# A change to a kernel

A Trainium2 kernel in raw Bass. Each change is traced through the code before it is run; then its result is given, and at the end why.

## The inputs

From the reference program:

~~~python
kernel_name = 'mk_flamingo_gated_d1_seqx_r8_6fd95e'
~~~

The reference program's inputs, by name, type and shape:

~~~text
x: float32 [32, 56, 256]
ctx_1024: float32 [32, 1500, 128]
mask_BxS2_bf1: bool [32, 1500]
g_xattn: float32 [1]
g_ffn: float32 [1]
L0_xattn_Wq: float32 [256, 2048]
L0_xattn_Wk: float32 [128, 1024]
L0_xattn_Wv: float32 [128, 1024]
L0_xattn_Wo: float32 [2048, 256]
L0_ffn_gate_w: float32 [8, 256]
L0_ffn_router_bias: float32 [8]
L0_ffn_W1: float32 [8, 256, 176]
L0_ffn_W3: float32 [8, 256, 176]
L0_ffn_W2: float32 [8, 176, 256]
L0_ffn_sw1: float32 [352, 256]
L0_ffn_sw3: float32 [352, 256]
L0_ffn_sw2: float32 [256, 352]
~~~

## The kernel

This version passes the check below. Parts that the changes do not touch are left out, as marked.

~~~python
from contextlib import ExitStack
import concourse.bass as bass
from concourse import mybir
F32, F16, BF16, U8 = mybir.dt.float32, mybir.dt.float16, mybir.dt.bfloat16, mybir.dt.uint8
ACT = mybir.ActivationFunctionType
ALU = mybir.AluOpType
AX = mybir.AxisListType
B, T, D = 32, 56, 256
S, DV = 1500, 128
H, KV, DH = 16, 8, 128
E, TOPK, INTER, NSH = 8, 2, 176, 352
NC = 12
SP = S // NC
Q = H * T
NQ = Q // 128
HALF = Q // 2
NSEG, SEG = 3, S // 3
GB = 8
G = B // GB
GT = GB * T
NT, TT = 4, GT // 4
KD = D // 128
HID = E * INTER + NSH
NH = -(-HID // 128)
HLAST = HID - (NH - 1) * 128
VC = DV + 1
EPS = 1e-5
MASKED = -1e30
WS = 64.0
NS = 256.0
LOW = 32
NPB = 4
LAG = 3
SEG_SLOTS = [(3,), (0, 2, 3), (1,), (0,), (0,), (0, 2, 3), (0, 2, 3), (0, 2, 3), (0, 2, 3), (0, 2), (), ()]
OUT_SLOTS, MAX_SLOT, ROW_SLOTS = ((3, 2), (4, 2)), (10, 0), ((10, 3), (11, 0))
N_SEG = NQ * NSEG
N_M, N_O = N_SEG + 1 + len(ROW_SLOTS), len(OUT_SLOTS)
def turn_plan(has_next, has_last):
    plan, n = [[[] for _ in range(4)] for _ in range(NC)], 0
    for k in range(NC):
        for slot in SEG_SLOTS[k] if has_next else ():
            plan[k][slot].append(("seg", n))
            n += 1
    assert n == (N_SEG if has_next else 0)
    if has_next:
        plan[MAX_SLOT[0]][MAX_SLOT[1]].append(("max", 0))
        for j, (k, slot) in enumerate(ROW_SLOTS):
            plan[k][slot].append(("row", j))
    if has_last:
        for j, (k, slot) in enumerate(OUT_SLOTS):
            plan[k][slot].append(("out", j))
    return plan
def build(nc, x, ctx, ctxT, mask, maskT, g_xattn, g_ffn, wqT, wkT, wvT, wo, gateT, rbias, w1, w3, w2, ident, blocks,
          expand, before, low, out):
    with ExitStack() as stack:
        def sb(name, shape, dt):
            return stack.enter_context(nc.sbuf_tensor(name, shape, dt))
        def ps(name, shape, dt):
            return stack.enter_context(nc.psum_tensor(name, shape, dt))
        def sem(name):
            return stack.enter_context(nc.semaphore(name))
        sc_ps = [ps(f"sc_ps{i}", [128, 2, 512], F32) for i in range(2)]
        o_ps = ps("o_ps", [128, 3, 512], F32)
        a_ps = ps("a_ps", [128, 512], F32)
        m_hl = [sb(f"m_{p}", [128, KD, H, 128], F16) for p in ("hi", "lo")]
        n_hl = [sb(f"n_{p}", [128, H, D], F16) for p in ("hi", "lo")]
        w1_hl = [sb(f"w1_{p}", [128, KD, NH * 128], F16) for p in ("hi", "lo")]
        w3_hl = [sb(f"w3_{p}", [128, KD, NH * 128], F16) for p in ("hi", "lo")]
        w2_hl = [sb(f"w2_{p}", [128, NH, D], F16) for p in ("hi", "lo")]
        gate_sb = sb("gate_sb", [128, KD, E], F32)
        bias_sb = sb("bias_sb", [128, E], F32)
        id_sb = sb("id_sb", [128, 128], F32)
# ... lines 73 to 75 left out
        gates_in = sb("gates_in", [128, 2], F32)
        gates_th = sb("gates_th", [128, 2], F32)
        gates = sb("gates", [128, 2], F32)
        nothing = sb("nothing", [128, 4], F32)
        low_rows = sb("low_rows", [64, 1], F32)
        q_all = sb("q_all", [128, GB, 2, Q], F16)
        q_st = sb("q_st", [128, 2, 2, Q], F16)
# ... lines 83 to 87 left out
        cv = [keys[:, u, 2 * S:].rearrange("p (c n) -> p c n", c=NC) for u in range(2)]
        mask_n = sb("mask_n", [128, NC], U8)
        mask_b = sb("mask_b", [128, S], BF16)
        mask_c = sb("mask_c", [128, 2, NC], F32)
        spread_w = sb("spread_w", [128, 128], BF16)
        shift_m = sb("shift_m", [128, Q], BF16)
        shift_b = sb("shift_b", [128, 2, Q], F32)
        p_f = sb("p_f", [128, 2, Q], F32)
        p_hl = sb("p_hl", [128, NPB, 2, Q], F16)
        h_hl = p_hl
        s_f = p_f[:, 0, :].rearrange("p (u n) -> p u n", u=2)
        v_f = p_f[:, 1, :].rearrange("p (u n) -> p u n", u=2)
        max_junk = sb("max_junk", [128, SEG], BF16)
        maxes = sb("maxes", [128, NQ, NSEG], F32)
        neg_max = sb("neg_max", [128, NQ], F32)
        neg_pad = sb("neg_pad", [128, 128], F32)
        max_hi = sb("max_hi", [64, 128], BF16)
        max_rest = sb("max_rest", [64, 128], F32)
        den = sb("den", [128, NQ], F32)
        rden = sb("rden", [128, NQ], F32)
        o_f = sb("o_f", [128, NQ, DV], F32)
        xg = sb("xg", [128, NT, D], F32)
        xn = sb("xn", [128, NT, D], F32)
        xt_f = o_f[:, :, :].rearrange("p j d -> p (j d)").rearrange("p (k n) -> p k n", k=KD)
        xt_hl = [sb(f"xt_{p}", [128, KD, GT], F16) for p in ("hi", "lo")]
        proj_t = xt_f
        stats = sb("stats", [128, NT, 6], F32)
# ... lines 115 to 118 left out
        r_exp = sb("r_exp", [128, NT, E], F32)
# ... lines 120 to 127 left out
        g_pad = sb("g_pad", [128, NT, 128], F32)
        g_hi = sb("g_hi", [64, GT], F16)
        g_t = sb("g_t", [128, GT], F16)
# ... lines 131 to 147 left out
        mask_ready = sem("mask_ready")
# ... lines 149 to 157 left out
        a_full = sem("a_full")
        a_used = sem("a_used")
        neg_ready = sem("neg_ready")
        shift_ready = sem("shift_ready")
        o_ready = sem("o_ready")
        ot_hi = sem("ot_hi")
        dve_m = sem("dve_m")
        dve_o = sem("dve_o")
# ... lines 166 to 185 left out
        g_ready = sem("g_ready")
# ... lines 187 to 203 left out
        N_CONSTS = 9
        N_ZERO = 8
        N_MIX = 2 * H
# ... lines 207 to 210 left out
        def mix_ps(n):
            b = banks[n % 4][:, 0:2 * 128]
            return b.rearrange("p (k n) -> p k n", k=KD) if n < H else b
        def turns_before(g, i):
            return g * ((N_M + N_O) * GB) + (i * (N_M + N_O) + (N_M if isinstance(i, int) and i == 0 else N_M - N_O))
        STEPS_M = 2
        SPLIT_CT_AT, SPLIT_C_AT = 0, 4
        def m_of(b):
            return b * STEPS_M
        def body_loop(eng, per_batch):
            def run(g):
                half = g * (GB // 2)
                per_batch(g, 0, 0, half, True, False)
                with eng.Fori(0, (GB - 2) // 2) as r:
                    per_batch(g, r * 2 + 1, 1, half + r, False, False)
                    per_batch(g, r * 2 + 2, 0, half + r + 1, False, False)
                per_batch(g, GB - 1, 1, half + (GB // 2 - 1), False, True)
            return run
# ... lines 229 to 251 left out
            def batch(g, i, u, v, first, last):
                b = g * GB + i
                sp.wait_ge(split_done, b * 2 + 1)
                sp.dma_start(ct_f[:, :], ctxT[bass.ds(b, 1)].rearrange("b d s -> (b d) s")).then_inc(ctx_in, 16)
                sp.dma_start(mask_u8[:, :], maskT[bass.ds(b, 1), :].rearrange("b s -> (b s)").partition_broadcast(128)
                             ).then_inc(ctx_in, 16)
                sp.dma_start(mask_n[0:SP, :], mask[bass.ds(b, 1), :].rearrange("b (p c) -> (b p) c", c=NC)
                             ).then_inc(ctx_in, 16)
                sp.dma_start(c_f[0:SP, :, :], ctx[bass.ds(b, 1)].rearrange("b (p c) d -> (b p) c d", c=NC)
                             ).then_inc(ctx_in, 16)
                sp.wait_ge(q_ready, g * H + H)
                if not first:
                    sp.wait_ge(scored, b * NC - NC + 1)
                sp.dma_start(q_st[:, u, :, :], q_all[:, bass.ds(i, 1), :, :].rearrange("p b u q -> p (b u) q")
                             ).then_inc(staged[u], 16)
# ... lines 267 to 286 left out
            def split_ct(b, u):
                pool.wait_ge(ct_hi_ready, b + 1)
                nc.gpsimd.tensor_tensor(ct[u][1], ct_f[:, :], ct[u][0], ALU.subtract).then_inc(split_done, 1)
            def split_c(b, u):
                pool.wait_ge(c_hi_ready, b + 1)
                nc.gpsimd.tensor_tensor(cv[u][0:SP, :, VC:], c_f[0:SP, :, :], cv[u][0:SP, :, 0:DV], ALU.subtract
                                        ).then_inc(split_done, 1)
            def batch(g, i, u, v, first, last):
                b = g * GB + i
                for k in range(NC):
                    pool.wait_ge(p_f_ready, b * NC + k + 1)
                    nc.gpsimd.tensor_tensor(p_hl[0:SP, k % NPB, 1, :], p_f[0:SP, k % 2, :], p_hl[0:SP, k % NPB, 0, :],
                                            ALU.subtract).then_inc(p_ready, 1)
                    if not last and k == SPLIT_CT_AT:
                        split_ct(b + 1, 1 - u)
                    if not last and k == SPLIT_C_AT + 1:
                        split_c(b + 1, 1 - u)
# ... lines 304 to 309 left out
        def _(act):
# ... lines 311 to 323 left out
            def layer_norm(n):
                act.wait_ge(ln_step, n * 3 + 3)
                nc.scalar.activation(sd[0:TT, :], var_eps[0:TT, :], ACT.Sqrt).then_inc(ln_sd, 1)
                for k in range(KD):
                    act.wait_ge(xt_full, n * KD + k + 1)
                    nc.scalar.activation(xt_f[:, k, :], o_ps[:, k, 0:GT], ACT.Copy)
                    nc.scalar.activation(xt_hl[0][:, k, :], o_ps[:, k, 0:GT], ACT.Copy).then_inc(xt_hi_ready, 1)
            def split_ct(b, u, first):
                act.wait_ge(ctx_in, b * 64 + 64)
                if not first:
                    act.wait_ge(scored, b * NC - NC + 1)
                nc.scalar.activation(ct[u][0], ct_f[:, :], ACT.Copy).then_inc(ct_hi_ready, 1)
            def split_c(b, u, first):
                if not first:
                    act.wait_ge(summed, b * NC - NC)
                nc.scalar.activation(cv[u][0:SP, :, 0:DV], c_f[0:SP, :, :], ACT.Copy).then_inc(c_hi_ready, 1)
            def masks(b, u):
                act.wait_ge(neg_ready, b + 1)
                nc.scalar.activation(mask_b[:, :], mask_u8[:, :], ACT.Copy, scale=-MASKED, bias=MASKED
                                     )
                nc.scalar.activation(mask_c[0:SP, u, :], mask_n[0:SP, :], ACT.Copy, scale=-MASKED, bias=MASKED
                                     ).then_inc(mask_ready, 1)
            def row_turn(b, u, j, turn):
                act.wait_ge(a_full, turn)
                nc.scalar.activation(shift_b[:, u, j * HALF:(j + 1) * HALF], a_ps[:, 0:HALF], ACT.Copy
                                     ).then_inc(a_used, 1)
            def out_turn(b, j, i_last):
                lo, hi = (0, 512) if j == 0 else (512, Q)
                act.wait_ge(a_full, i_last)
                nc.scalar.activation(q_all[:, bass.ds(b[1], 1), 0, lo:hi].rearrange("p b q -> p (b q)"),
                                     a_ps[:, 0:hi - lo], ACT.Copy).then_inc(ot_hi, 1)
            def batch(g, i, u, v, first, last):
                b = g * GB + i
                plan = turn_plan(not last, not first)
                turn, base = [0], turns_before(g, i)
                def fill(k, slots):
                    for kind, j in sum([plan[k][slot] for slot in slots], []):
                        turn[0] += 1
                        if kind == "out":
                            out_turn((b, i - 1), j, base + turn[0])
                        if kind == "row":
                            row_turn(b + 1, 1 - u, j, base + turn[0])
                for k in range(NC):
                    n = b * NC + k
                    fill(k, (0, 1))
                    if k == SPLIT_CT_AT and not last:
                        split_ct(b + 1, 1 - u, first)
                    act.wait_ge(shifted, n + 1)
                    if not (first and k < NPB):
                        act.wait_ge(summed, n - NPB + 1)
                    scores = sc_ps[k % 2][0:SP, :, 0:HALF]
                    nc.scalar.activation(p_hl[0:SP, k % NPB, 0, :].rearrange("p (a n) -> p a n", a=2), scores,
                                         ACT.Exp).then_inc(p_hi_ready, 1)
                    if not (first and k < 2):
                        act.wait_ge(p_ready, n - 1)
                    nc.scalar.activation(p_f[0:SP, k % 2, :].rearrange("p (a n) -> p a n", a=2), scores,
                                         ACT.Exp).then_inc(p_f_ready, 1)
                    fill(k, (2, 3))
                    if k == SPLIT_CT_AT and not last:
                        masks(b + 1, 1 - u)
                    if k == SPLIT_C_AT and not last:
                        split_c(b + 1, 1 - u, first)
            run = body_loop(act, batch)
            with act.Fori(0, G) as g:
# ... lines 388 to 397 left out
                split_ct(b0, 0, True)
                masks(b0, 0)
                split_c(b0, 0, True)
                for j in range(2):
                    row_turn(b0, 0, j, g * ((N_M + N_O) * GB) + N_SEG + 2 + j)
                run(g)
                for j in range(N_O):
                    out_turn((b0 + GB - 1, GB - 1), j, g * ((N_M + N_O) * GB) + (N_M + N_O) * GB - N_O + j + 1)
                for k in range(KD):
                    act.wait_ge(proj_full, g * KD + k + 1)
                    nc.scalar.activation(proj_t[:, k, :], banks[k][:, 0:GT], ACT.Copy).then_inc(proj_copied, 1)
                layer_norm(g * 2 + 1)
                act.wait_ge(logits_full, g + 1)
                nc.scalar.activation(r_exp[0:TT, :, :].rearrange("p t e -> p (t e)"), a_ps[0:TT, 0:NT * E], ACT.Exp,
                                     scale=-1.0).then_inc(r_exp_ready, 1)
                for j in range(NH):
                    act.wait_ge(h_full, g * NH + j + 1)
# ... lines 415 to 423 left out
        def _(dve):
            dve.sem_inc(neg_ready, 1)
            nc.vector.memset(shift_m[:, :], 0.0).then_inc(zeroed_dve, 1)
            nc.vector.memset(neg_pad[:, :], 0.0).then_inc(zeroed_dve, 1)
            nc.vector.memset(nothing[:, 1:3], 0.0)
            nc.vector.memset(g_pad[:, :, :], 0.0).then_inc(zeroed_dve, 1)
            dve.wait_ge(zeroed_dve, 3)
            nc.vector.memset(g_pad[:, :, E:E + 1], 1.0).then_inc(zeroed_dve, 1)
# ... lines 432 to 447 left out
            dve.wait_ge(gates_ready, 2)
            dve.wait_ge(zeroed_dve, 4)
            dve.wait_ge(consts_in, 16 * N_CONSTS)
            def carry_wait():
                nc.vector.tensor_copy(nothing[:, 1:2], nothing[:, 2:3])
            def layer_norm(n):
                for t in range(NT):
                    s = nc.vector.bn_stats(stats[0:TT, t, :], xg[0:TT, t, :])
                s.then_inc(ln_step, 1)
                dve.wait_ge(ln_step, n * 3 + 1)
                carry_wait()
                for t in range(NT):
                    s = nc.vector.bn_aggr(mv[0:TT, t, :], stats[0:TT, t, :])
                s.then_inc(ln_step, 1)
                dve.wait_ge(ln_step, n * 3 + 2)
                nc.vector.tensor_scalar(var_eps[0:TT, :], mv[0:TT, :, 1], EPS, None, ALU.add).then_inc(ln_step, 1)
                dve.wait_ge(ln_sd, n + 1)
                nc.vector.reciprocal(rstd[0:TT, :], sd[0:TT, :]).then_inc(ln_rstd, 1)
                dve.wait_ge(ln_rstd, n + 1)
                for t in range(NT):
                    nc.vector.tensor_scalar(xn[0:TT, t, :], xg[0:TT, t, :], mv[0:TT, t, 0:1], rstd[0:TT, t:t + 1],
                                            ALU.subtract, ALU.mult).then_inc(xn_ready, 1)
                for k in range(KD):
                    dve.wait_ge(xt_hi_ready, n * KD + k + 1)
                    nc.vector.tensor_tensor(xt_hl[1][:, k, :], o_ps[:, k, 0:GT], xt_hl[0][:, k, :], ALU.subtract
                                            ).then_inc(xt_ready, 1)
            def seg(b, u, n, turn):
                dve.wait_ge(a_full, turn)
                if n == 0:
                    dve.wait_ge(mask_ready, b + 1)
                carry_wait()
                j, s = n // NSEG, n % NSEG
                nc.vector.tensor_tensor_reduce(max_junk[:, :], a_ps[:, 0:SEG], mask_b[:, s * SEG:(s + 1) * SEG],
                                               1.0, -3e38, ALU.add, ALU.max, maxes[:, j, s:s + 1]
                                               ).then_inc(a_used, 1)
                return j, s
            def negate(b, turn):
                dve.wait_ge(a_used, turn)
                nc.vector.tensor_reduce(neg_max[:, :], maxes[:, :, :], AX.X, ALU.max, negate=True).then_inc(dve_m, 1)
                dve.wait_ge(dve_m, m_of(b) + 1)
                for at in (0, LOW):
                    s = nc.vector.tensor_scalar(neg_pad[:, at:at + NQ], neg_max[:, :], 1e28, None, ALU.min)
                s.then_inc(neg_ready, 1)
            def shift(b, turn):
                dve.wait_ge(a_full, turn)
                nc.vector.tensor_copy(max_hi[:, :], a_ps[0:64, 0:128]).then_inc(dve_m, 1)
                dve.wait_ge(dve_m, m_of(b) + 2)
                nc.vector.scalar_tensor_tensor(max_rest[:, :], max_hi[:, :], low_rows[:, 0:1], a_ps[0:64, 0:128],
                                               ALU.mult, ALU.add).then_inc(a_used, 1)
                dve.wait_ge(a_used, turn)
                nc.vector.tensor_tensor(shift_m[0:64, :].rearrange("p (j n) -> p j n", j=NQ), blocks_sb[:, :, :],
                                        max_rest[:, :].unsqueeze(1).broadcast_to([64, NQ, 128]), ALU.mult
                                        ).then_inc(shift_ready, 1)
            def normalise(b):
                dve.wait_ge(summed, b * NC + NC)
                six = o_ps[:, 0:2, 0:3 * VC].rearrange("p a (j n) -> p a j n", j=3)
                one = o_ps[:, 2, 0:VC]
                nc.vector.tensor_scalar(den[:, 0:6].rearrange("p (a j) -> p a j", a=2), six[:, :, :, DV], 1e-30, None,
                                        ALU.max)
                nc.vector.tensor_scalar(den[:, 6:7], one[:, DV:VC], 1e-30, None, ALU.max).then_inc(dve_o, 1)
                dve.wait_ge(dve_o, b * 2 + 1)
                nc.vector.reciprocal(rden[:, :], den[:, :]).then_inc(dve_o, 1)
                dve.wait_ge(dve_o, b * 2 + 2)
                for a in range(2):
                    nc.vector.tensor_tensor(o_f[:, 3 * a:3 * a + 3, :], six[:, a, :, 0:DV],
                                            rden[:, 3 * a:3 * a + 3].unsqueeze(2).broadcast_to([128, 3, DV]), ALU.mult)
                nc.vector.tensor_scalar(o_f[:, 6, :], one[:, 0:DV], rden[:, 6:7], None, ALU.mult).then_inc(o_ready, 1)
            def out_turn(b, i, j):
                lo, hi = (0, 512) if j == 0 else (512, Q)
                dve.wait_ge(ot_hi, b * N_O + j + 1)
                nc.vector.tensor_tensor(q_all[:, bass.ds(i, 1), 1, lo:hi].rearrange("p b q -> p (b q)"),
                                        a_ps[:, 0:hi - lo],
                                        q_all[:, bass.ds(i, 1), 0, lo:hi].rearrange("p b q -> p (b q)"),
                                        ALU.subtract).then_inc(a_used, 1)
            def add_shift(b, k, u, turns):
                dve.wait_ge(scored, b * NC + k + 2)
                if k == 0:
                    dve.wait_ge(a_used, turns)
                halves = sc_ps[k % 2][0:SP, :, 0:HALF]
                nc.vector.scalar_tensor_tensor(halves, halves, mask_c[0:SP, u, k:k + 1],
                                               shift_b[0:SP, u, :].rearrange("p (a n) -> p a n", a=2),
                                               ALU.add, ALU.add).then_inc(shifted, 1)
            def take(kind, j, g, i, u, turn):
                b = g * GB + i
                if kind == "seg":
                    seg(b + 1, 1 - u, j, turn)
                    if j == N_SEG - 1:
                        negate(b + 1, turn)
                elif kind == "max":
                    shift(b + 1, turn)
                elif kind == "out":
                    out_turn(b - 1, i - 1, j)
            def batch(g, i, u, v, first, last):
                b = g * GB + i
                plan = turn_plan(not last, not first)
                turn, base = 0, turns_before(g, i)
                for k in range(NC):
                    for slot in range(4):
                        if slot == 1:
                            if k == LAG - 1 and not first:
                                normalise(b - 1)
                            add_shift(b, k, u, base)
                        for kind, j in plan[k][slot]:
                            turn += 1
                            take(kind, j, g, i, u, base + turn)
            run = body_loop(dve, batch)
            with dve.Fori(0, G) as g:
                dve.wait_ge(x_in, g * 16 + 16)
# ... lines 556 to 561 left out
                                                   q_all[:, :, 0, at], ALU.mult, ALU.subtract).then_inc(q_ready, 1)
                b0 = g * GB
                turn0 = g * ((N_M + N_O) * GB)
                for n in range(N_SEG):
                    seg(b0, 0, n, turn0 + n + 1)
                negate(b0, turn0 + N_SEG)
                shift(b0, turn0 + N_SEG + 1)
                run(g)
                normalise(b0 + GB - 1)
                for j in range(N_O):
                    out_turn(b0 + GB - 1, GB - 1, j)
                for t in range(NT):
                    if t == 0:
                        dve.wait_ge(proj_back, g * KD + KD)
# ... lines 576 to 610 left out
                                                w_rec[0:TT, :].unsqueeze(2).broadcast_to([TT, NT, E]), ALU.mult)
                s.then_inc(gate_ready, 1)
                dve.wait_ge(g_full, g + 1)
                nc.vector.tensor_copy(g_hi[:, :], a_ps[0:64, 0:GT]).then_inc(g_ready, 1)
                dve.wait_ge(g_ready, g * 2 + 1)
                nc.vector.scalar_tensor_tensor(g_t[0:64, :], g_hi[:, :], low_rows[:, 0:1], a_ps[0:64, 0:GT],
                                               ALU.mult, ALU.add).then_inc(g_ready, 1)
                for j in range(NH):
                    n = g * NH + j
# ... lines 620 to 631 left out
                                            ALU.subtract).then_inc(h_ready, 1)
                dve.wait_ge(h_used, g * NH + NH)
                for t in range(NT):
                    acc = (o_ps[0:TT, 2, :] if t < 2 else a_ps[0:TT, :])[:, (t % 2) * D:(t % 2 + 1) * D]
                    nc.vector.scalar_tensor_tensor(xg[0:TT, t, :], acc, gates[0:TT, 1:2], xg[0:TT, t, :],
                                                   ALU.mult, ALU.add).then_inc(y_ready, 1)
        @block.tensor
        def _(pe):
            def product(outs, lhs, rhs, first=True, last=True, **kw):
                mm = None
                for n, (a, c) in enumerate(((0, 0), (0, 1), (1, 0))):
                    mm = nc.tensor.matmul(outs, lhs[a], rhs[c], start=first and n == 0, stop=last and n == 2, **kw)
                return mm
# ... lines 645 to 662 left out
            def layer_norm(n):
                pe.wait_ge(xn_ready, n * NT + NT)
                for k in range(KD):
                    for t in range(NT):
                        mm = nc.tensor.transpose(o_ps[:, k, t * TT:(t + 1) * TT], xn[0:TT, t, k * 128:(k + 1) * 128],
                                                 id_sb[0:TT, 0:TT])
                    mm.then_inc(xt_full, 1)
                pe.wait_ge(xt_ready, n * KD + KD)
            def take(kind, j, g, i, u, v, turn, turn_free=True):
                b = g * GB + i
                if turn_free:
                    pe.wait_ge(a_used, turn - 1)
                if kind == "seg":
                    if j == 0:
                        pe.wait_ge(ct_hi_ready, b + 2)
                        pe.wait_ge(staged[1 - u], (v + u + 1) * 16)
                    t, s = j // NSEG, j % NSEG
                    mm = nc.tensor.matmul(a_ps[:, 0:SEG], q_st[:, 1 - u, 0, t * 128:(t + 1) * 128],
                                          ct[1 - u][0][:, s * SEG:(s + 1) * SEG], start=True, stop=True)
                elif kind == "row":
                    if j == 0:
                        pe.wait_ge(shift_ready, b + 2)
                    mm = nc.tensor.matmul(a_ps[:, 0:HALF], spread_w[:, :], shift_m[:, j * HALF:(j + 1) * HALF],
                                          start=True, stop=True)
                elif kind == "max":
                    pe.wait_ge(neg_ready, b + 3)
                    mm = nc.tensor.transpose(a_ps[:, 0:128], neg_pad[:, :], id_sb[:, :])
                else:
                    if j == 0:
                        pe.wait_ge(o_ready, b)
                    for t in (range(0, 4) if j == 0 else range(4, NQ)):
                        mm = nc.tensor.transpose(a_ps[:, (t % 4) * 128:(t % 4 + 1) * 128], o_f[:, t, :], id_sb[:, :])
                mm.then_inc(a_full, 1)
            def scores(b, k, u, v, first, slot0):
                n = b * NC + k
                if not (first and k < 2):
                    pe.wait_ge(p_f_ready, n - 1)
                if k == 0:
                    pe.wait_ge(split_done, b * 2 + 2)
                keys_k = slice(k * SP, (k + 1) * SP)
                for n_pass, (kp, qp) in enumerate(((0, 0), (0, 1), (1, 0))):
                    for a in range(2):
                        mm = nc.tensor.matmul(sc_ps[k % 2][0:SP, a, 0:HALF], ct[u][kp][:, keys_k],
                                              q_st[:, u, qp, a * HALF:(a + 1) * HALF], start=n_pass == 0, stop=n_pass == 2)
                    if n_pass == 0:
                        slot0()
                mm.then_inc(scored, 1)
            def weighted(b, k, u, first, slot2):
                pe.wait_ge(p_ready, b * NC + k + 1)
                if k == 0:
                    pe.wait_ge(split_done, b * 2 + 3)
                    if not first:
                        pe.wait_ge(o_ready, b)
                hi, lo = p_hl[0:SP, k % NPB, 0, :], p_hl[0:SP, k % NPB, 1, :]
                for t in range(NQ):
                    q = slice(t * 128, (t + 1) * 128)
                    to = o_ps[:, t // 3, (t % 3) * VC:(t % 3 + 1) * VC]
                    for n, (p, c, w) in enumerate(((hi, 0, VC), (hi, VC, DV), (lo, 0, VC))):
                        mm = nc.tensor.matmul(to[:, 0:w], p[:, q], cv[u][0:SP, k, c:c + w],
                                              start=k == 0 and t % 3 == 0 and n == 0, stop=k == NC - 1 and n == 2,
                                              skip_group_check=True)
                    if t == 3:
                        slot2()
                mm.then_inc(summed, 1)
            def batch(g, i, u, v, first, last):
                b = g * GB + i
                plan = turn_plan(not last, not first)
                base = turns_before(g, i)
                before = [0]
                def fill(k, slot):
                    for kind, j in plan[k][slot]:
                        before[0] += 1
                        take(kind, j, g, i, u, v, base + before[0])
                for k in range(NC):
                    if k == LAG - 1 and not first:
                        weighted(b - 1, NC - 1, 1 - u, False, lambda: None)
                    scores(b, k, u, v, first, lambda: fill(k, 0))
                    fill(k, 1)
                    if k >= LAG:
                        weighted(b, k - LAG, u, first, lambda: fill(k, 2))
                    elif k < LAG - 1 and not first:
                        weighted(b - 1, NC - LAG + k, 1 - u, False, lambda: fill(k, 2))
                    else:
                        fill(k, 2)
                    fill(k, 3)
            run = body_loop(pe, batch)
            with pe.Fori(0, G) as g:
# ... lines 750 to 757 left out
                b0 = g * GB
                turn0 = g * ((N_M + N_O) * GB)
                pe.wait_ge(q_ready, g * H + H)
                for n, (kind, j) in enumerate([("seg", j) for j in range(N_SEG)] + [("max", 0), ("row", 0), ("row", 1)]):
                    take(kind, j, g, -1, 1, g * (GB // 2) - 1, turn0 + n + 1, n > 0)
                run(g)
                for k in range(NC - LAG, NC):
                    weighted(b0 + GB - 1, k, 1, False, lambda: None)
                for j in range(N_O):
                    take("out", j, g, GB, 0, 0, turn0 + (N_M + N_O) * GB - N_O + j + 1)
                pe.wait_ge(a_used, turn0 + (N_M + N_O) * GB)
                for k in range(KD):
                    for h in range(H):
# ... lines 771 to 780 left out
                layer_norm(g * 2 + 1)
                for t in range(NT):
                    for k in range(KD):
                        mm = nc.tensor.matmul(a_ps[0:TT, t * E:(t + 1) * E], xt_f[:, k, t * TT:(t + 1) * TT],
                                              gate_sb[:, k, :], start=k == 0, stop=k == KD - 1)
                mm.then_inc(logits_full, 1)
                pe.wait_ge(gate_ready, g + 1)
                for t in range(NT):
                    mm = nc.tensor.transpose(a_ps[:, t * TT:(t + 1) * TT], g_pad[0:TT, t, :], id_sb[0:TT, 0:TT])
                mm.then_inc(g_full, 1)
                pe.wait_ge(g_ready, g * 2 + 2)
                def down(j):
                    pe.wait_ge(h_ready, g * NH + j + 1)
                    for t in range(NT):
                        acc = (o_ps[0:TT, 2, :] if t < 2 else a_ps[0:TT, :])[:, (t % 2) * D:(t % 2 + 1) * D]
                        hid = [h_hl[:, j % 2, p, t * TT:(t + 1) * TT] for p in range(2)]
                        mm = product(acc, hid, [w[:, j, :] for w in w2_hl], j == 0 and t % 2 == 0, j == NH - 1,
                                     skip_group_check=True)
                    mm.then_inc(h_used, 1)
# ... lines 800 to 813 left out
def kernel(x, ctx_1024, mask_BxS2_bf1, g_xattn, g_ffn, L0_xattn_Wq, L0_xattn_Wk, L0_xattn_Wv, L0_xattn_Wo,
# ... lines 815 to 819 left out
    def lay(a):
        return np.ascontiguousarray(a)
# ... lines 822 to 832 left out
    before = np.zeros((128, E * E), np.float32)
# ... lines 834 to 857 left out
    aps = {n: nc.dram_tensor(f"in_{n}", a.shape, mb.dt.from_np(a.dtype), kind="ExternalInput").ap()
           for n, a in arrays.items()}
    out = nc.dram_tensor("out", (B * T, D), F32, kind="ExternalOutput").ap()
# ... lines 861 to 864 left out
~~~

## The check

Each version is built for the chip and then run in the instruction-level simulator with its race detector on. The run must end, and the outputs must be finite and agree with the reference within bounds. A version can fail by a data race, a semaphore race, a deadlock, NaN or inf, wrong values, a read of memory that it has not written, or a refusal by the build. The simulator fills memory that was never written with NaN and refuses most reads of bytes that still belong to an earlier tile. The race detector takes semaphore waits and drains, with what follows from them, as order. Queue order serves between TensorE's matmuls and transposes, except in the row-tile case below; on another engine it does not order a compute instruction's write after an earlier compute instruction's read, whatever the distance. It also counts as data races, when nothing orders them, two engines on one PSUM bank and 32-partition quadrant, reads included; two matmuls from different row tiles of one tiling mode into one bank and quadrant; and two Pool instructions in which different Q7 cores both read or both write the same 16 partitions, the cores being counted from each operand's start partition. A wait on an engine's compute instruction covers its earlier compute instructions. Most reads of SBUF or PSUM bytes last written under another tensor's name are refused, padding included.

## Change 1, to the kernel above

~~~diff
--- before.py
+++ after.py
@@ -24,6 +24,7 @@
 NH = -(-HID // 128)
 HLAST = HID - (NH - 1) * 128
 VC = DV + 1
+CUT = 512 - 3 * VC
 EPS = 1e-5
 MASKED = -1e30
 WS = 64.0
@@ -31,10 +32,11 @@
 LOW = 32
 NPB = 4
 LAG = 3
-SEG_SLOTS = [(3,), (0, 2, 3), (1,), (0,), (0,), (0, 2, 3), (0, 2, 3), (0, 2, 3), (0, 2, 3), (0, 2), (), ()]
-OUT_SLOTS, MAX_SLOT, ROW_SLOTS = ((3, 2), (4, 2)), (10, 0), ((10, 3), (11, 0))
+SEG_SLOTS = [(3,), (0, 2, 3), (), (0, 3), (0, 3), (0, 2, 3), (0, 2), (0, 2), (0, 2, 3), (0, 2), (0,), ()]
+OUT_SLOTS, MAX_SLOT, ROW_SLOTS = ((3, 2), (4, 2)), (10, 3), ((11, 2), (11, 3))
 N_SEG = NQ * NSEG
 N_M, N_O = N_SEG + 1 + len(ROW_SLOTS), len(OUT_SLOTS)
+PROLOGUE = [("seg", j) for j in range(N_SEG)] + [("max", 0), ("row", 0), ("row", 1)]
 def turn_plan(has_next, has_last):
     plan, n = [[[] for _ in range(4)] for _ in range(NC)], 0
     for k in range(NC):
@@ -60,8 +62,8 @@
         def sem(name):
             return stack.enter_context(nc.semaphore(name))
         sc_ps = [ps(f"sc_ps{i}", [128, 2, 512], F32) for i in range(2)]
-        o_ps = ps("o_ps", [128, 3, 512], F32)
-        a_ps = ps("a_ps", [128, 512], F32)
+        o_ps = ps("o_ps", [128, 2, 512], F32)
+        a_ps = ps("a_ps", [128, 2, 512], F32)
         m_hl = [sb(f"m_{p}", [128, KD, H, 128], F16) for p in ("hi", "lo")]
         n_hl = [sb(f"n_{p}", [128, H, D], F16) for p in ("hi", "lo")]
         w1_hl = [sb(f"w1_{p}", [128, KD, NH * 128], F16) for p in ("hi", "lo")]
@@ -343,15 +345,11 @@
                                      )
                 nc.scalar.activation(mask_c[0:SP, u, :], mask_n[0:SP, :], ACT.Copy, scale=-MASKED, bias=MASKED
                                      ).then_inc(mask_ready, 1)
-            def row_turn(b, u, j, turn):
+            def out_turn(b, j, turn, a):
+                lo, hi = (0, 512) if j == 0 else (512, Q)
                 act.wait_ge(a_full, turn)
-                nc.scalar.activation(shift_b[:, u, j * HALF:(j + 1) * HALF], a_ps[:, 0:HALF], ACT.Copy
-                                     ).then_inc(a_used, 1)
-            def out_turn(b, j, i_last):
-                lo, hi = (0, 512) if j == 0 else (512, Q)
-                act.wait_ge(a_full, i_last)
                 nc.scalar.activation(q_all[:, bass.ds(b[1], 1), 0, lo:hi].rearrange("p b q -> p (b q)"),
-                                     a_ps[:, 0:hi - lo], ACT.Copy).then_inc(ot_hi, 1)
+                                     a_ps[:, a, 0:hi - lo], ACT.Copy).then_inc(ot_hi, 1)
             def batch(g, i, u, v, first, last):
                 b = g * GB + i
                 plan = turn_plan(not last, not first)
@@ -360,9 +358,7 @@
                     for kind, j in sum([plan[k][slot] for slot in slots], []):
                         turn[0] += 1
                         if kind == "out":
-                            out_turn((b, i - 1), j, base + turn[0])
-                        if kind == "row":
-                            row_turn(b + 1, 1 - u, j, base + turn[0])
+                            out_turn((b, i - 1), j, base + turn[0], (turn[0] - 1) % 2)
                 for k in range(NC):
                     n = b * NC + k
                     fill(k, (0, 1))
@@ -398,17 +394,15 @@
                 split_ct(b0, 0, True)
                 masks(b0, 0)
                 split_c(b0, 0, True)
-                for j in range(2):
-                    row_turn(b0, 0, j, g * ((N_M + N_O) * GB) + N_SEG + 2 + j)
                 run(g)
                 for j in range(N_O):
-                    out_turn((b0 + GB - 1, GB - 1), j, g * ((N_M + N_O) * GB) + (N_M + N_O) * GB - N_O + j + 1)
+                    out_turn((b0 + GB - 1, GB - 1), j, g * ((N_M + N_O) * GB) + (N_M + N_O) * GB - N_O + j + 1, j)
                 for k in range(KD):
                     act.wait_ge(proj_full, g * KD + k + 1)
                     nc.scalar.activation(proj_t[:, k, :], banks[k][:, 0:GT], ACT.Copy).then_inc(proj_copied, 1)
                 layer_norm(g * 2 + 1)
                 act.wait_ge(logits_full, g + 1)
-                nc.scalar.activation(r_exp[0:TT, :, :].rearrange("p t e -> p (t e)"), a_ps[0:TT, 0:NT * E], ACT.Exp,
+                nc.scalar.activation(r_exp[0:TT, :, :].rearrange("p t e -> p (t e)"), a_ps[0:TT, 0, 0:NT * E], ACT.Exp,
                                      scale=-1.0).then_inc(r_exp_ready, 1)
                 for j in range(NH):
                     act.wait_ge(h_full, g * NH + j + 1)
@@ -471,13 +465,13 @@
                     dve.wait_ge(xt_hi_ready, n * KD + k + 1)
                     nc.vector.tensor_tensor(xt_hl[1][:, k, :], o_ps[:, k, 0:GT], xt_hl[0][:, k, :], ALU.subtract
                                             ).then_inc(xt_ready, 1)
-            def seg(b, u, n, turn):
+            def seg(b, n, turn, a):
                 dve.wait_ge(a_full, turn)
                 if n == 0:
                     dve.wait_ge(mask_ready, b + 1)
                 carry_wait()
                 j, s = n // NSEG, n % NSEG
-                nc.vector.tensor_tensor_reduce(max_junk[:, :], a_ps[:, 0:SEG], mask_b[:, s * SEG:(s + 1) * SEG],
+                nc.vector.tensor_tensor_reduce(max_junk[:, :], a_ps[:, a, 0:SEG], mask_b[:, s * SEG:(s + 1) * SEG],
                                                1.0, -3e38, ALU.add, ALU.max, maxes[:, j, s:s + 1]
                                                ).then_inc(a_used, 1)
                 return j, s
@@ -488,11 +482,14 @@
                 for at in (0, LOW):
                     s = nc.vector.tensor_scalar(neg_pad[:, at:at + NQ], neg_max[:, :], 1e28, None, ALU.min)
                 s.then_inc(neg_ready, 1)
-            def shift(b, turn):
+            def row(b, u, j, turn, a):
                 dve.wait_ge(a_full, turn)
-                nc.vector.tensor_copy(max_hi[:, :], a_ps[0:64, 0:128]).then_inc(dve_m, 1)
+                nc.vector.tensor_copy(shift_b[:, u, j * HALF:(j + 1) * HALF], a_ps[:, a, 0:HALF]).then_inc(a_used, 1)
+            def shift(b, turn, a):
+                dve.wait_ge(a_full, turn)
+                nc.vector.tensor_copy(max_hi[:, :], a_ps[0:64, a, 0:128]).then_inc(dve_m, 1)
                 dve.wait_ge(dve_m, m_of(b) + 2)
-                nc.vector.scalar_tensor_tensor(max_rest[:, :], max_hi[:, :], low_rows[:, 0:1], a_ps[0:64, 0:128],
+                nc.vector.scalar_tensor_tensor(max_rest[:, :], max_hi[:, :], low_rows[:, 0:1], a_ps[0:64, a, 0:128],
                                                ALU.mult, ALU.add).then_inc(a_used, 1)
                 dve.wait_ge(a_used, turn)
                 nc.vector.tensor_tensor(shift_m[0:64, :].rearrange("p (j n) -> p j n", j=NQ), blocks_sb[:, :, :],
@@ -501,22 +498,24 @@
             def normalise(b):
                 dve.wait_ge(summed, b * NC + NC)
                 six = o_ps[:, 0:2, 0:3 * VC].rearrange("p a (j n) -> p a j n", j=3)
-                one = o_ps[:, 2, 0:VC]
+                one = [o_ps[:, 0, 3 * VC:], o_ps[:, 1, 3 * VC:3 * VC + VC - CUT]]
                 nc.vector.tensor_scalar(den[:, 0:6].rearrange("p (a j) -> p a j", a=2), six[:, :, :, DV], 1e-30, None,
                                         ALU.max)
-                nc.vector.tensor_scalar(den[:, 6:7], one[:, DV:VC], 1e-30, None, ALU.max).then_inc(dve_o, 1)
+                nc.vector.tensor_scalar(den[:, 6:7], one[1][:, DV - CUT:VC - CUT], 1e-30, None, ALU.max).then_inc(dve_o, 1)
                 dve.wait_ge(dve_o, b * 2 + 1)
                 nc.vector.reciprocal(rden[:, :], den[:, :]).then_inc(dve_o, 1)
                 dve.wait_ge(dve_o, b * 2 + 2)
                 for a in range(2):
                     nc.vector.tensor_tensor(o_f[:, 3 * a:3 * a + 3, :], six[:, a, :, 0:DV],
                                             rden[:, 3 * a:3 * a + 3].unsqueeze(2).broadcast_to([128, 3, DV]), ALU.mult)
-                nc.vector.tensor_scalar(o_f[:, 6, :], one[:, 0:DV], rden[:, 6:7], None, ALU.mult).then_inc(o_ready, 1)
-            def out_turn(b, i, j):
+                nc.vector.tensor_scalar(o_f[:, 6, 0:CUT], one[0], rden[:, 6:7], None, ALU.mult)
+                nc.vector.tensor_scalar(o_f[:, 6, CUT:DV], one[1][:, 0:DV - CUT], rden[:, 6:7], None, ALU.mult
+                                        ).then_inc(o_ready, 1)
+            def out_turn(b, i, j, a):
                 lo, hi = (0, 512) if j == 0 else (512, Q)
                 dve.wait_ge(ot_hi, b * N_O + j + 1)
                 nc.vector.tensor_tensor(q_all[:, bass.ds(i, 1), 1, lo:hi].rearrange("p b q -> p (b q)"),
-                                        a_ps[:, 0:hi - lo],
+                                        a_ps[:, a, 0:hi - lo],
                                         q_all[:, bass.ds(i, 1), 0, lo:hi].rearrange("p b q -> p (b q)"),
                                         ALU.subtract).then_inc(a_used, 1)
             def add_shift(b, k, u, turns):
@@ -527,16 +526,18 @@
                 nc.vector.scalar_tensor_tensor(halves, halves, mask_c[0:SP, u, k:k + 1],
                                                shift_b[0:SP, u, :].rearrange("p (a n) -> p a n", a=2),
                                                ALU.add, ALU.add).then_inc(shifted, 1)
-            def take(kind, j, g, i, u, turn):
-                b = g * GB + i
+            def take(kind, j, g, i, u, base, n):
+                b, turn, a = g * GB + i, base + n, (n - 1) % 2
                 if kind == "seg":
-                    seg(b + 1, 1 - u, j, turn)
+                    seg(b + 1, j, turn, a)
                     if j == N_SEG - 1:
                         negate(b + 1, turn)
                 elif kind == "max":
-                    shift(b + 1, turn)
+                    shift(b + 1, turn, a)
+                elif kind == "row":
+                    row(b + 1, 1 - u, j, turn, a)
                 elif kind == "out":
-                    out_turn(b - 1, i - 1, j)
+                    out_turn(b - 1, i - 1, j, a)
             def batch(g, i, u, v, first, last):
                 b = g * GB + i
                 plan = turn_plan(not last, not first)
@@ -549,7 +550,7 @@
                             add_shift(b, k, u, base)
                         for kind, j in plan[k][slot]:
                             turn += 1
-                            take(kind, j, g, i, u, base + turn)
+                            take(kind, j, g, i, u, base, turn)
             run = body_loop(dve, batch)
             with dve.Fori(0, G) as g:
                 dve.wait_ge(x_in, g * 16 + 16)
@@ -562,14 +563,12 @@
                                                    q_all[:, :, 0, at], ALU.mult, ALU.subtract).then_inc(q_ready, 1)
                 b0 = g * GB
                 turn0 = g * ((N_M + N_O) * GB)
-                for n in range(N_SEG):
-                    seg(b0, 0, n, turn0 + n + 1)
-                negate(b0, turn0 + N_SEG)
-                shift(b0, turn0 + N_SEG + 1)
+                for n, (kind, j) in enumerate(PROLOGUE):
+                    take(kind, j, g, -1, 1, turn0, n + 1)
                 run(g)
                 normalise(b0 + GB - 1)
                 for j in range(N_O):
-                    out_turn(b0 + GB - 1, GB - 1, j)
+                    out_turn(b0 + GB - 1, GB - 1, j, j)
                 for t in range(NT):
                     if t == 0:
                         dve.wait_ge(proj_back, g * KD + KD)
@@ -611,9 +610,9 @@
                                                 w_rec[0:TT, :].unsqueeze(2).broadcast_to([TT, NT, E]), ALU.mult)
                 s.then_inc(gate_ready, 1)
                 dve.wait_ge(g_full, g + 1)
-                nc.vector.tensor_copy(g_hi[:, :], a_ps[0:64, 0:GT]).then_inc(g_ready, 1)
+                nc.vector.tensor_copy(g_hi[:, :], a_ps[0:64, 0, 0:GT]).then_inc(g_ready, 1)
                 dve.wait_ge(g_ready, g * 2 + 1)
-                nc.vector.scalar_tensor_tensor(g_t[0:64, :], g_hi[:, :], low_rows[:, 0:1], a_ps[0:64, 0:GT],
+                nc.vector.scalar_tensor_tensor(g_t[0:64, :], g_hi[:, :], low_rows[:, 0:1], a_ps[0:64, 0, 0:GT],
                                                ALU.mult, ALU.add).then_inc(g_ready, 1)
                 for j in range(NH):
                     n = g * NH + j
@@ -632,7 +631,7 @@
                                             ALU.subtract).then_inc(h_ready, 1)
                 dve.wait_ge(h_used, g * NH + NH)
                 for t in range(NT):
-                    acc = (o_ps[0:TT, 2, :] if t < 2 else a_ps[0:TT, :])[:, (t % 2) * D:(t % 2 + 1) * D]
+                    acc = a_ps[0:TT, t // 2, (t % 2) * D:(t % 2 + 1) * D]
                     nc.vector.scalar_tensor_tensor(xg[0:TT, t, :], acc, gates[0:TT, 1:2], xg[0:TT, t, :],
                                                    ALU.mult, ALU.add).then_inc(y_ready, 1)
         @block.tensor
@@ -668,30 +667,30 @@
                                                  id_sb[0:TT, 0:TT])
                     mm.then_inc(xt_full, 1)
                 pe.wait_ge(xt_ready, n * KD + KD)
-            def take(kind, j, g, i, u, v, turn, turn_free=True):
-                b = g * GB + i
-                if turn_free:
-                    pe.wait_ge(a_used, turn - 1)
+            def take(kind, j, g, i, u, v, base, n, banks_free=False):
+                b, a = g * GB + i, (n - 1) % 2
+                if not banks_free:
+                    pe.wait_ge(a_used, base + (n - 2))
                 if kind == "seg":
                     if j == 0:
                         pe.wait_ge(ct_hi_ready, b + 2)
                         pe.wait_ge(staged[1 - u], (v + u + 1) * 16)
                     t, s = j // NSEG, j % NSEG
-                    mm = nc.tensor.matmul(a_ps[:, 0:SEG], q_st[:, 1 - u, 0, t * 128:(t + 1) * 128],
+                    mm = nc.tensor.matmul(a_ps[:, a, 0:SEG], q_st[:, 1 - u, 0, t * 128:(t + 1) * 128],
                                           ct[1 - u][0][:, s * SEG:(s + 1) * SEG], start=True, stop=True)
                 elif kind == "row":
                     if j == 0:
                         pe.wait_ge(shift_ready, b + 2)
-                    mm = nc.tensor.matmul(a_ps[:, 0:HALF], spread_w[:, :], shift_m[:, j * HALF:(j + 1) * HALF],
+                    mm = nc.tensor.matmul(a_ps[:, a, 0:HALF], spread_w[:, :], shift_m[:, j * HALF:(j + 1) * HALF],
                                           start=True, stop=True)
                 elif kind == "max":
                     pe.wait_ge(neg_ready, b + 3)
-                    mm = nc.tensor.transpose(a_ps[:, 0:128], neg_pad[:, :], id_sb[:, :])
+                    mm = nc.tensor.transpose(a_ps[:, a, 0:128], neg_pad[:, :], id_sb[:, :])
                 else:
                     if j == 0:
                         pe.wait_ge(o_ready, b)
                     for t in (range(0, 4) if j == 0 else range(4, NQ)):
-                        mm = nc.tensor.transpose(a_ps[:, (t % 4) * 128:(t % 4 + 1) * 128], o_f[:, t, :], id_sb[:, :])
+                        mm = nc.tensor.transpose(a_ps[:, a, (t % 4) * 128:(t % 4 + 1) * 128], o_f[:, t, :], id_sb[:, :])
                 mm.then_inc(a_full, 1)
             def scores(b, k, u, v, first, slot0):
                 n = b * NC + k
@@ -716,11 +715,14 @@
                 hi, lo = p_hl[0:SP, k % NPB, 0, :], p_hl[0:SP, k % NPB, 1, :]
                 for t in range(NQ):
                     q = slice(t * 128, (t + 1) * 128)
-                    to = o_ps[:, t // 3, (t % 3) * VC:(t % 3 + 1) * VC]
+                    pieces = [(t // 3, (t % 3) * VC, 0, VC)] if t < 6 else [(0, 3 * VC, 0, CUT), (1, 3 * VC, CUT, VC)]
                     for n, (p, c, w) in enumerate(((hi, 0, VC), (hi, VC, DV), (lo, 0, VC))):
-                        mm = nc.tensor.matmul(to[:, 0:w], p[:, q], cv[u][0:SP, k, c:c + w],
-                                              start=k == 0 and t % 3 == 0 and n == 0, stop=k == NC - 1 and n == 2,
-                                              skip_group_check=True)
+                        for bank, at, c0, c1 in pieces:
+                            c1 = min(c1, w)
+                            mm = nc.tensor.matmul(o_ps[:, bank, at:at + c1 - c0], p[:, q],
+                                                  cv[u][0:SP, k, c + c0:c + c1],
+                                                  start=k == 0 and t in (0, 3) and n == 0,
+                                                  stop=k == NC - 1 and n == 2, skip_group_check=True)
                     if t == 3:
                         slot2()
                 mm.then_inc(summed, 1)
@@ -732,7 +734,7 @@
                 def fill(k, slot):
                     for kind, j in plan[k][slot]:
                         before[0] += 1
-                        take(kind, j, g, i, u, v, base + before[0])
+                        take(kind, j, g, i, u, v, base, before[0])
                 for k in range(NC):
                     if k == LAG - 1 and not first:
                         weighted(b - 1, NC - 1, 1 - u, False, lambda: None)
@@ -758,13 +760,13 @@
                 b0 = g * GB
                 turn0 = g * ((N_M + N_O) * GB)
                 pe.wait_ge(q_ready, g * H + H)
-                for n, (kind, j) in enumerate([("seg", j) for j in range(N_SEG)] + [("max", 0), ("row", 0), ("row", 1)]):
-                    take(kind, j, g, -1, 1, g * (GB // 2) - 1, turn0 + n + 1, n > 0)
+                for n, (kind, j) in enumerate(PROLOGUE):
+                    take(kind, j, g, -1, 1, g * (GB // 2) - 1, turn0, n + 1, banks_free=n < 2)
                 run(g)
                 for k in range(NC - LAG, NC):
                     weighted(b0 + GB - 1, k, 1, False, lambda: None)
                 for j in range(N_O):
-                    take("out", j, g, GB, 0, 0, turn0 + (N_M + N_O) * GB - N_O + j + 1)
+                    take("out", j, g, GB, 0, 0, turn0 + (N_M + N_O) * GB - N_O, j + 1)
                 pe.wait_ge(a_used, turn0 + (N_M + N_O) * GB)
                 for k in range(KD):
                     for h in range(H):
@@ -781,18 +783,18 @@
                 layer_norm(g * 2 + 1)
                 for t in range(NT):
                     for k in range(KD):
-                        mm = nc.tensor.matmul(a_ps[0:TT, t * E:(t + 1) * E], xt_f[:, k, t * TT:(t + 1) * TT],
+                        mm = nc.tensor.matmul(a_ps[0:TT, 0, t * E:(t + 1) * E], xt_f[:, k, t * TT:(t + 1) * TT],
                                               gate_sb[:, k, :], start=k == 0, stop=k == KD - 1)
                 mm.then_inc(logits_full, 1)
                 pe.wait_ge(gate_ready, g + 1)
                 for t in range(NT):
-                    mm = nc.tensor.transpose(a_ps[:, t * TT:(t + 1) * TT], g_pad[0:TT, t, :], id_sb[0:TT, 0:TT])
+                    mm = nc.tensor.transpose(a_ps[:, 0, t * TT:(t + 1) * TT], g_pad[0:TT, t, :], id_sb[0:TT, 0:TT])
                 mm.then_inc(g_full, 1)
                 pe.wait_ge(g_ready, g * 2 + 2)
                 def down(j):
                     pe.wait_ge(h_ready, g * NH + j + 1)
                     for t in range(NT):
-                        acc = (o_ps[0:TT, 2, :] if t < 2 else a_ps[0:TT, :])[:, (t % 2) * D:(t % 2 + 1) * D]
+                        acc = a_ps[0:TT, t // 2, (t % 2) * D:(t % 2 + 1) * D]
                         hid = [h_hl[:, j % 2, p, t * TT:(t + 1) * TT] for p in range(2)]
                         mm = product(acc, hid, [w[:, j, :] for w in w2_hl], j == 0 and t % 2 == 0, j == NH - 1,
                                      skip_group_check=True)
~~~

### Trace

**Step 1. Hunks in order.**
- Constants: `CUT` = 512 - 387 = 125. New `SEG_SLOTS`, `MAX_SLOT` (10,3), `ROW_SLOTS` (11,2) and (11,3), and `PROLOGUE`.
- PSUM: `o_ps` goes from 3 banks to 2, `a_ps` from 1 to 2.
- ACT: `row_turn` goes, its prologue calls too. `out_turn` and `r_exp` get a bank index.
- DVE: `seg`, `shift`, `out_turn` get bank `a`. New `row` writes `shift_b` and increments `a_used`. `normalise` reads its seventh tile in two parts. The prologue runs through `take`. The gate read and the FFN read change banks.
- PE: `take` waits `a_used >= base + n - 2` on bank `(n-1) % 2`. `weighted` splits t=6. Logits, gate transposes and `down` move.

**Step 2. PSUM space.** `sc_ps` takes 2 × 2 banks, `o_ps` 2, `a_ps` 2: 8 banks of 2 KiB, which fills the 16 KiB. Unprinted users of `o_ps` and the definition of `banks` (partly left out) cannot be tested. The printed users index `o_ps` only with 0 and 1.

**Step 3. Does the plan still hold 21 segs?** Counts are 1, 3, 0, 2, 2, 3, 2, 2, 3, 2, 1, 0, running 1, 4, 4, 6, 8, 11, 13, 15, 18, 20, 21. The assert holds. `N_M` = 24 and `N_O` = 2 as before.

**Step 4. Do the three engines agree on the bank?** The bank comes from the local n, so every base must be even. The prologue base is 208g. Batch 0 has 208g + 24, batch 1 has +48, batch 2 has +74, batch 7 has +204. The closing outs use 208g + 206 with n = 1, 2, hence banks 0 and 1, matching ACT's and DVE's argument `j`. All are even. ACT counts every kind in `turn[0]`, and DVE walks the same slots in order.

**Step 5. Can PE overwrite a bank in use?** Turn T waits for `a_used` T-2, the last turn on its bank. All increments now come from DVE in order: `seg`, `shift`, `row`, `out_turn`. With ACT's row increments gone, no two engines compete on `a_used`. For an out, ACT reads first and increments `ot_hi`; DVE waits on it, reads, then increments `a_used`, so the two never meet in a bank. Other turns have a single reader. Turns 1 and 2 skip the wait. For g > 0 the last readers are DVE's FFN additions, which precede its `q_ready` increments of the next group, and PE waits `q_ready >= g*H+H`. Turn 3 waits for turn0 + 1.

**Step 6. `shift_b` now written by DVE.** The read in `add_shift` at k=0 follows `wait_ge(a_used, base)`, and base includes both row turns of that batch. The write into half 1-u follows reads by `add_shift(b-1, 11)`. Queue order does not cover that, but `row` waits `a_full`, whose matmul follows `shift_ready >= b+2`, posted by DVE after those reads. The copy is 448 fp32 from PSUM to SBUF, legal.

**Step 7. Late max and rows: a cycle?** Seg 20 is at (10,0); `negate` follows and brings `neg_ready` to b+3. PE's transpose at (10,3) waits exactly that. DVE runs `add_shift(10)` in between, and its `scored` was posted before PE's slot 3. `shift` then posts `shift_ready`; PE needs it at (11,2), inside `weighted(b, 8)`. DVE reaches `row` after `add_shift(11)`, whose `scored` precedes (11,2). Row 1 needs only the max turn used. At (3,2) the out waits `o_ready >= b`, posted by `normalise(b-1)` at DVE's k=2. The seg at (4,0) waits for that out, which ACT serves after the k=3 exponentials. No loop forms.

**Step 8. ACT loses a wait.** `row_turn` made ACT wait for late `a_full` values. Does `masks(b+1)` still follow the last read of `mask_c[1-u]` in `add_shift(b-1, 11)`? ACT waited `shifted` for that very k before its exponential. `mask_b` is guarded by `neg_ready >= b+2`. `split_ct` has `scored` and `split_c` has `summed`. Outside a group's prologue and first batch, all are closed by their own waits.

**Step 9. Seventh output tile.** For t=6, n=0: bank 0 columns 387:512 take cv 0:125, bank 1 columns 387:391 take cv 125:129. n=1: cv 129:254 and 254:257 (3 wide). n=2 repeats n=0 with `lo`. Each output stays in its bank. The start flag is set only at t=0 and t=3 with k=0, and clears the has_written bits of the entire bank for the quadrants written, as the Trainium skill's PSUM page says. So t=6's first matmul overwrites in both banks and later ones add; no later start clears a partial sum. `summed` sits on the last piece.

**Step 10. `normalise`.** `one[0]` is 125 wide and goes to `o_f[:, 6, 0:125]`. `one[1]` is 4 wide: columns 0:3 are values, and 3:4 is the denominator, cv column 128. Each instruction has at most one PSUM tensor input. `o_ready` on the last instruction covers the earlier one. PE's `weighted(b, 0)` waits for it.

**Step 11. FFN.** `down` uses `a_ps` bank 0 for t=0,1 and bank 1 for t=2,3, start at t%2 == 0 with j=0. The gate transposes in bank 0 were consumed before `g_ready >= g*2+2`. Bank 1's last out precedes the wait for 208g + 208. DVE's additions wait `h_used`.

**Step 12. Does double buffering remove an order inside DVE?** Before, `a_full` T+1 implied `a_used` T, so seg T had ended before seg T+1. Now it implies only T-1. Both segs write the single `max_junk`, and both `carry_wait` copies write `nothing[:, 1:2]`. Nobody reads either as a result: `nothing[:, 2:3]` is the only source. `maxes` columns differ, and `negate` waits for its own last turn. So this is write after write on one strictly in-order queue, with at least one other Vector instruction between the two writers each time. The check names write-after-read as not ordered by a queue, and says less of write-after-write. The setup waits `zeroed_dve` between two overlapping `g_pad` memsets, a hint against. The Trainium skill's VectorE page says a held next op does not start until the pipe empties, and that one intervening op removed the measured staleness. That favours harmless writes, but the printed lines do not close it.

**Step 13. Weighing.** Turns, banks, flags and ranges agree on all engines. The riskiest new access by data is PE's write at turn T while DVE reads turn T-1, closed by `pe.wait_ge(a_used, base + (n - 2))` and the even bases. The open point is the unread `max_junk` overwrite, which would be a data race if the detector counts it. A pass is forecast, with that reservation.

Verdict before the run: it passes the check (chance of passing: 60 in 100).

### Result

The version failed with a data race.

~~~text
RaceCondition: Single-core race (core 0)
WRITE(nothing) without proper synchronization with prior op WRITE(nothing) which is DVE instruction #77, but this WRITE is only synchronized with DVE instructions through #76.
Prior Instruction I-1519 : DVE TensorCopy wait:S[mask_ready]>=R[DVE_tmp_1516] out=[dt.float32@nothing_set+1:[[4, 128], [1, 1]]] in=[dt.float32@nothing_set+2:[[4, 128], [1, 1]]] 
Current Instruction I-1524 : DVE TensorCopy wait:S[a_full]>=R[DVE_tmp_1521] out=[dt.float32@nothing_set+1:[[4, 128], [1, 1]]] in=[dt.float32@nothing_set+2:[[4, 128], [1, 1]]] 
~~~

## Trying a fix

Step 12 names this write pair: DVE instruction #77 (I-1519) is seg 0's `carry_wait`, I-1524 is seg 1's, ordered only through #76. A repair must make each `seg` wait for `a_used` `turn - 1`; that one wait in `seg` also orders `max_junk`.

~~~diff
--- before.py
+++ after.py
@@ -468,4 +468,5 @@
             def seg(b, n, turn, a):
                 dve.wait_ge(a_full, turn)
+                dve.wait_ge(a_used, turn - 1)
                 if n == 0:
                     dve.wait_ge(mask_ready, b + 1)
~~~

The new wait covers the previous turn's reduction and every earlier Vector instruction, so both `nothing` and `max_junk` are overwritten in order. Its increment comes from an instruction that DVE has already issued, so it closes no cycle, and at turn 1 it asks for `208g`, already reached. PE still fills the other bank. The remaining risk is a second fault in the moved turns, the seventh output tile or left-out lines that use the moved banks. Chance of passing: 83 in 100.

The patched version passed the check.

The run confirms that one added wait removes the reported race and that no second fault shows; the patched version was not run on a chip. The patch cures the fault. PE keeps both banks; `seg` gives up starting before that post. "A repair must" is too strong: one scratch per bank, for both `nothing` and `max_junk`, could serve instead.

## Why change 1 failed

The deciding rule comes from the check, and the first run bears it out: semaphore waits and drains order Vector instructions, and queue order does not stand in for them, even between two writes.

In the kernel before the change, `pe.wait_ge(a_used, turn - 1)` protected these lines: `a_full` T+1 implied `a_used` T, whose reduction follows copy T on DVE. For turn 2 of the prologue `banks_free=n < 2` leaves no `a_used` wait at all.

For a chip the printed code points to the pair being harmless: both copies write the same zero, and no printed line reads the destination. The Trainium skill's DRAIN warning concerns reads after writes, not this pair.

The trace in hindsight. Step 12 reached the exact pair, "both `carry_wait` copies write `nothing[:, 1:2]`", and the lost order. It then leaned to "harmless writes" because nobody reads the result and one Vector instruction lies between. Both points concern what the chip would do; the check asks for a wait or a drain. The `dve.wait_ge(zeroed_dve, 3)` between overlapping memsets fits that rule, though it does not prove it. For turn 2 the step's T-1 is no turn of this group, as Step 5 had noted in saying that turns 1 and 2 skip the wait.

Step 13 named only the `max_junk` overwrite as open. That pair was unordered in the same way, though the run did not report it, and the wait in the patched version orders both. Step 5 checked only the PSUM banks against the looser wait, not the DVE scratch that depended on it.

To carry over. When a PSUM buffer is doubled and its reuse wait loosened by one turn, check every single-copy scratch that consecutive turns write on one Vector queue, unread dummy outputs included. For this checker each such write must be ordered after the previous one by a semaphore wait or a drain, directly or through what follows from them.
